# A change to a kernel

A Trainium2 kernel in raw Bass. Each change is traced through the code before it is run; then its result is given, and at the end why.

## The inputs

From the reference program:

~~~python
kernel_name = 'mk_xattn_seq_d2_seqx_r8_81db83'
~~~

The reference program's inputs, by name, type and shape:

~~~text
x: float32 [64, 64, 256]
ctx_2048: float32 [64, 64, 256]
mask_1x1xSxS2_fc1: float32 [1, 1, 64, 64]
mask_Bx1xSxS2_ff1: float32 [64, 1, 64, 64]
L0_xattn_ln1_s: float32 [256]
L0_xattn_ln1_b: float32 [256]
L0_xattn_w_qkv: float32 [256, 768]
L0_xattn_b_qkv: float32 [768]
L0_xattn_w_ao: float32 [256, 256]
L0_xattn_b_ao: float32 [256]
L0_xattn_ln2_s: float32 [256]
L0_xattn_ln2_b: float32 [256]
L0_xattn_w_q: float32 [256, 256]
L0_xattn_b_q: float32 [256]
L0_xattn_w_kv: float32 [256, 512]
L0_xattn_b_kv: float32 [512]
L0_xattn_w_co: float32 [256, 256]
L0_xattn_b_co: float32 [256]
L0_xattn_ln3_s: float32 [256]
L0_xattn_ln3_b: float32 [256]
L0_xattn_w1: float32 [256, 1024]
L0_xattn_b1: float32 [1024]
L0_xattn_w2: float32 [1024, 256]
L0_xattn_b2: float32 [256]
L1_xattn_ln1_w: float32 [256]
L1_xattn_ln1_b: float32 [256]
L1_xattn_ln2_w: float32 [256]
L1_xattn_ln2_b: float32 [256]
L1_xattn_maa_x: float32 [256]
L1_xattn_maa_w1: float32 [256, 160]
L1_xattn_maa_w2: float32 [5, 32, 256]
L1_xattn_maa_stack: float32 [1, 5, 256]
L1_xattn_time_decay: float32 [256]
L1_xattn_td_w1: float32 [256, 64]
L1_xattn_td_w2: float32 [64, 256]
L1_xattn_u: float32 [32, 8, 1]
L1_xattn_Wr: float32 [256, 256]
L1_xattn_Wk: float32 [256, 256]
L1_xattn_Wv: float32 [256, 256]
L1_xattn_Wg: float32 [256, 256]
L1_xattn_Wo: float32 [256, 256]
L1_xattn_gn_w: float32 [256]
L1_xattn_gn_b: float32 [256]
L1_xattn_ffn_maa_k: float32 [256]
L1_xattn_ffn_maa_r: float32 [256]
L1_xattn_Wfk: float32 [256, 256]
L1_xattn_Wfr: float32 [256, 256]
L1_xattn_Wfv: float32 [256, 256]
~~~

## The kernel

This version passes the check below. Parts that the changes do not touch are left out, as marked.

~~~python
import concourse.bass as bass
from concourse import mybir
from contextlib import ExitStack
import numpy as np
FP32 = mybir.dt.float32
ALU = mybir.AluOpType
ACT = mybir.ActivationFunctionType
AX = mybir.AxisListType
B, S, C = 64, 64, 256
P = 128
HALVES = C // P
TILES = B * S // P
# ... lines 13 to 22 left out
RH, RS = 32, 8
HPH = RH // HALVES
DM, DD, NMIX = 32, 64, 5
COLS = {}
for _name, _n in (("ln1_s", 2), ("ln1_b", 2), ("b_q_self", 2), ("b_k_self", 2), ("b_v_self", 2),
# ... lines 28 to 32 left out
    COLS[_name] = (sum(n for _, n in COLS.values()), _n)
NCOLS = sum(n for _, n in COLS.values())
# ... lines 35 to 40 left out
def semaphores(nc, ctx, *names):
    return [ctx.enter_context(nc.semaphore(n)) for n in names]
def col(core, name, i):
    return core.cols[:, COLS[name][0] + i:COLS[name][0] + i + 1]
def load_phase(core, dram):
    nc = core.nc
    whole = {name: (core.weights[name][:, :], dram[name]) for name in (*FIRST_WEIGHTS, *SECOND_WEIGHTS)}
    bias_rows = [(core.rows[:, n, :], dram["rows"][n:n + 1, :].partition_broadcast(P)) for n in range(3)]
    loads = {
        "self": [(core.cols[:, :], dram["cols"]), (core.ident[:, :], dram["ident"]), whole["w_qkv"],
                 (core.parity[:, :], dram["parity"]), (core.self_mask[:, :], dram["self_mask"]), *bias_rows,
                 whole["w_ao"]],
# ... lines 53 to 62 stand in the diff
        [prepared] = semaphores(nc, ctx, "prepared")
        x_loaded = semaphores(nc, ctx, *(f"x_part{i}_loaded" for i in range(parts)))
        block = ctx.enter_context(nc.Block())
        n = TILES // parts
        @block.sync
        def _(sp):
# ... lines 69 to 77 stand in the diff
                act.dma_start(dst, src).then_inc(core.loaded["self"], 16)
        @block.gpsimd
        def _(pool):
# ... lines 81 to 92 stand in the diff
                dve.wait_ge(x_loaded[i], 16)
# ... lines 94 to 99 stand in the diff
        step, var_ready, std_ready = semaphores(nc, ctx, f"{name}_step", f"{name}_var_ready", f"{name}_std_ready")
        block = ctx.enter_context(nc.Block())
        st = core.stats[:, :].rearrange("p (t s) -> p t s", s=6)
        mean_even, m2_even, mean_odd, m2_odd = (st[:, :, i] for i in (1, 2, 4, 5))
        a, b, c = (core.norm_tmp[:, i, :] for i in range(3))
        if phase:
            @block.sync
            def _(sp):
                sp.wait_ge(core.loaded[phase], core.load_counts[phase])
        @block.vector
        def _(dve):
            nc.vector.tensor_tensor(a, m2_even, m2_odd, ALU.add)
            nc.vector.tensor_tensor(b, mean_even, mean_odd, ALU.subtract)
            nc.vector.tensor_tensor(core.neg_mean[:, :], mean_even, mean_odd, ALU.add).then_inc(step, 1)
            dve.wait_ge(step, 1)
            nc.vector.tensor_tensor(b, b, b, ALU.mult).then_inc(step, 1)
            dve.wait_ge(step, 2)
            nc.vector.tensor_scalar(b, b, 0.25, None, ALU.mult).then_inc(step, 1)
            dve.wait_ge(step, 3)
            nc.vector.scalar_tensor_tensor(out=c, in0=a, scalar=1.0 / C, in1=b, op0=ALU.mult,
                                           op1=ALU.add).then_inc(var_ready, 1)
            dve.wait_ge(std_ready, 1)
            nc.vector.reciprocal(core.rstd[:, :], a).then_inc(step, 1)
            dve.wait_ge(step, 4)
            nc.vector.scalar_tensor_tensor(out=core.neg_mean[:, :], in0=core.neg_mean[:, :], scalar=-0.5,
                                           in1=core.rstd[:, :], op0=ALU.mult, op1=ALU.mult)
        @block.scalar
        def _(act):
            act.wait_ge(var_ready, 1)
            nc.scalar.activation(a, c, ACT.Sqrt, bias=core.eps[:, :]).then_inc(std_ready, 1)
def attention_phase(core, cross):
    nc = core.nc
    kind = "cross" if cross else "self"
    n = int(cross)
    ln_s, ln_b = ("ln2_s", "ln2_b") if cross else ("ln1_s", "ln1_b")
    wq, q0 = (core.w["w_q"], 0) if cross else (core.w["w_qkv"], 0)
    wk, k0 = (core.w["w_kv"], 0) if cross else (core.w["w_qkv"], C)
    wv, v0 = (core.w["w_kv"], C) if cross else (core.w["w_qkv"], 2 * C)
    wo = core.w["w_co"] if cross else core.w["w_ao"]
    with ExitStack() as ctx:
        def sb(name, shape):
            return ctx.enter_context(nc.sbuf_tensor(f"{kind}_{name}", shape, FP32))
# ... lines 142 to 153 left out
        encT = sb("encT", [P, HALVES, P]) if cross else None
        kvT = encT if cross else lnT
        tr, qk, vv, proj = (core.banks[i] for i in (0, 1, 2, 7))
        tr, trh = tr[:, 0:C], tr[:, C:2 * C]
# ... lines 158 to 163 left out
        [prepared] = semaphores(nc, ctx, f"{kind}_prepared")
        (xn_ready, xnT_ready, ln_ready, qk_ready, v_ready, q_copied, v_copied, scores_ready, masked, biased, max_ready,
         shifted, probs_ready, probsT_ready, probsT_copied, out_ready, recip_ready, heads_ready, headsT_ready,
         headsT_copied, proj_ready, x_ready, bias_added, enc_loaded, k_copied, k_spread_pool,
         k_spread_act) = semaphores(nc, ctx, *(f"{kind}_{s}" for s in names))
        block = ctx.enter_context(nc.Block())
        def there(t):
            return not isinstance(t, int) or t < TILES
        if cross:
            @block.sync
            def _(sp):
                def load(t):
                    sp.dma_start(encT[:, :, :], core.dram["enc"][:, :, ds(t, P)]).then_inc(enc_loaded, 16)
                load(0)
# ... lines 178 to 183 stand in the diff
                last = eng.tensor_tensor(
                    k_heads[rows, :, 2 * g:2 * g + 2, :],
                    kT[rows, :, :].unsqueeze(2).to_broadcast([32, HALVES * BPT, 2, S]),
                    core.parity[rows, :].unsqueeze(1).unsqueeze(3).to_broadcast([32, HALVES * BPT, 2, S]), ALU.mult)
            return last
        @block.gpsimd
        def _(pool):
            def add_bias(t):
                pool.wait_ge(xn_ready, t + 1)
                if later(t):
                    pool.wait_ge(k_spread_pool, t)
                xt = core.x[:, ds(t, C)]
                nc.gpsimd.tensor_tensor(xt, xt, core.rows[:, n, :], ALU.add).then_inc(bias_added, 1)
            def spread(t):
                pool.wait_ge(bias_added, t + 1)
                pool.wait_ge(k_copied, t + 1)
                spread_keys(nc.gpsimd, POOL_GROUPS).then_inc(k_spread_pool, 1)
            add_bias(0)
            spread(0)
            with pool.Fori(1, TILES) as t:
                add_bias(t)
                spread(t)
        @block.tensor
        def _(pe):
            def transpose_in(t):
# ... lines 209 to 213 left out
                for half in range(HALVES):
                    last = nc.tensor.transpose(tr[:, half * P:(half + 1) * P], xn[:, half * P:(half + 1) * P],
                                               core.ident[:, :])
                last.then_inc(xnT_ready, 1)
            def project_qk(t):
                pe.wait_ge(ln_ready, t + 1)
                if cross:
                    pe.wait_ge(enc_loaded, 16 * t + 16)
                for dst, w, c0, src in ((0, wq, q0, lnT), (HALVES, wk, k0, kvT)):
                    for half in range(HALVES):
                        for kb in range(HALVES):
                            last = nc.tensor.matmul(
                                qk[:, (dst + half) * P:(dst + half + 1) * P],
                                w[:, kb, c0 + half * P:c0 + (half + 1) * P], src[:, kb, :],
                                start=(kb == 0), stop=(kb == HALVES - 1))
                last.then_inc(qk_ready, 1)
            def project_v(t):
                if later(t):
                    pe.wait_ge(v_copied, t)
                for kb in range(HALVES):
                    last = nc.tensor.matmul(vv[:, 0:C], kvT[:, kb, :], wv[:, kb, v0:v0 + C],
                                            start=(kb == 0), stop=(kb == HALVES - 1))
# ... lines 236 to 276 left out
            def project_out(t):
# ... lines 278 to 280 left out
                for kb in range(HALVES):
                    last = nc.tensor.matmul(proj[:, 0:C], headsT[:, kb, :], wo[:, kb, :],
                                            start=(kb == 0), stop=(kb == HALVES - 1))
# ... lines 284 to 316 left out
        def _(act):
# ... lines 318 to 347 left out
            def spread(t, g):
                act.wait_ge(k_copied, t + 1)
                rows = slice(32 * g, 32 * (g + 1))
# ... lines 351 to 410 left out
            act.wait_ge(prepared, 1)
# ... lines 412 to 428 left out
        def _(dve):
# ... lines 430 to 452 left out
            def divide(t):
                dve.wait_ge(out_ready, t + 1)
                for b in range(BPT):
                    rows = slice(b * S, (b + 1) * S)
# ... lines 457 to 462 left out
                for b in range(BPT):
                    rows = slice(b * S, (b + 1) * S)
# ... lines 465 to 485 left out
            nc.vector.tensor_scalar_mul(core.q_bias[:, n, :], core.cols[:, b_q:b_q + 2], HD ** -0.5).then_inc(prepared, 1)
            mask, bias = (core.cross_mask, core.cross_bias) if cross else (core.self_mask, core.self_bias)
            nc.vector.tensor_scalar(bias[:, :], mask[:, :], -1.0, MASKED, ALU.add, ALU.mult).then_inc(prepared, 1)
            dve.wait_ge(prepared, 2)
# ... lines 490 to 496 left out
def gelu_phase(core):
    nc = core.nc
    n4 = 4
    runs, hidden = TILES // n4, F1 // P
    w1, w2 = core.w["w1"], core.w["w2"]
    with ExitStack() as ctx:
        def sb(name, shape):
            return ctx.enter_context(nc.sbuf_tensor(f"gelu_{name}", shape, FP32))
# ... lines 505 to 507 left out
        tr = core.banks[0:2]
# ... lines 509 to 511 left out
        (xn_ready, xnT_ready, ln_ready, up_ready, gelu_ready, down_ready, x_ready,
         bias_added) = semaphores(nc, ctx, *(f"gelu_{s}" for s in names))
        block = ctx.enter_context(nc.Block())
        @block.gpsimd
        def _(pool):
            with pool.Fori(0, runs) as s:
                pool.wait_ge(xn_ready, s + 1)
                xs = core.x[:, ds(s, n4 * C)].rearrange("p (j c) -> p j c", j=n4)
                nc.gpsimd.tensor_tensor(xs, xs, core.rows[:, 2, :].unsqueeze(1).to_broadcast([P, n4, C]),
                                        ALU.add).then_inc(bias_added, 1)
        @block.tensor
        def _(pe):
            def transpose(s):
# ... lines 525 to 527 left out
                for half in range(HALVES):
                    for j in range(n4):
                        last = nc.tensor.transpose(tr[half][:, j * P:(j + 1) * P],
                                                   xn[:, j, half * P:(half + 1) * P], core.ident[:, :])
                last.then_inc(xnT_ready, 1)
            def up(s):
                pe.wait_ge(ln_ready, s + 1)
                for h in range(hidden):
                    if h >= len(up_banks) or later(s):
                        pe.wait_ge(gelu_ready, s * hidden + h + 1 - len(up_banks))
                    for kb in range(HALVES):
                        last = nc.tensor.matmul(up_banks[h % len(up_banks)], w1[:, kb, h * P:(h + 1) * P],
                                                lnT[:, kb, :], start=(kb == 0), stop=(kb == HALVES - 1))
                    last.then_inc(up_ready, 1)
            def down(s):
# ... lines 543 to 545 left out
                for j in range(n4):
                    for h in range(hidden):
                        last = nc.tensor.matmul(down_banks[j // 2][:, (j % 2) * C:(j % 2 + 1) * C],
                                                hT[:, h, j * P:(j + 1) * P], w2[:, h, :],
# ... lines 550 to 562 left out
        @block.scalar
        def _(act):
            def copy_in(s):
                act.wait_ge(xnT_ready, s + 1)
                for half in range(HALVES):
                    last = nc.scalar.activation(lnT[:, half, :], tr[half], ACT.Identity,
                                                scale=col(core, "ln3_s", half), bias=col(core, "ln3_b", half))
                last.then_inc(ln_ready, 1)
            def gelus(s):
                if later(s):
                    act.wait_ge(down_ready, 2 * s)
                for h in range(hidden):
                    act.wait_ge(up_ready, s * hidden + h + 1)
                    nc.scalar.activation(hT[:, h, :], up_banks[h % len(up_banks)], ACT.Gelu_apprx_tanh,
                                         bias=col(core, "b1", h)).then_inc(gelu_ready, 1)
            copy_in(0)
            gelus(0)
            copy_in(1)
            with act.Fori(1, runs - 1) as s:
                gelus(s)
                copy_in(s + 1)
            gelus(runs - 1)
        @block.vector
        def _(dve):
            def normalise(s):
                if later(s):
                    dve.wait_ge(xnT_ready, s)
                for j in range(n4):
                    t = s * n4 + j
                    last = nc.vector.tensor_scalar(xn[:, j, :], core.x[:, ds(t, C)], core.rstd[:, ds(t, 1)],
                                                   core.neg_mean[:, ds(t, 1)], ALU.mult, ALU.add)
                last.then_inc(xn_ready, 1)
            def add_residual(s):
                for j in range(n4):
                    t = s * n4 + j
                    if j % 2 == 0:
                        dve.wait_ge(down_ready, 2 * s + j // 2 + 1)
                    if j == 0:
                        dve.wait_ge(bias_added, s + 1)
                    xt = core.x[:, ds(t, C)]
                    nc.vector.tensor_tensor(xt, down_banks[j // 2][:, (j % 2) * C:(j % 2 + 1) * C], xt,
                                            ALU.add).then_inc(x_ready, 1)
                for j in range(n4):
                    t = s * n4 + j
                    dve.wait_ge(x_ready, t + 1)
                    nc.vector.bn_stats(core.stats[:, ds(t, 6)], core.x[:, ds(t, C)])
            normalise(0)
            normalise(1)
            add_residual(0)
            with dve.Fori(1, runs - 1) as s:
                normalise(s + 1)
                add_residual(s)
            add_residual(runs - 1)
MIX = (1, 0, 3, 2, 4)
NW, NK, NR, NV, NG = range(NMIX)
CH = 2
RT = CH * P
# ... lines 620 to 629 left out
def recurrence_phase(core):
    nc = core.nc
    w = core.w
    with ExitStack() as ctx:
        def sb(name, shape):
            return ctx.enter_context(nc.sbuf_tensor(f"rec_{name}", shape, FP32))
        xn = sb("xn", [P, CH, C])
# ... lines 637 to 646 stand in the diff
        rT = sb("rT", [P, 2, HALVES, RT])
        vT = sb("vT", [P, 2, HALVES, RT])
        wT = sb("wT", [P, 2, HALVES * RB, S])
        bonus = sb("bonus", [P, HALVES, RT])
# ... lines 651 to 654 left out
        o_sq = sb("o_sq", [P, CH * C])
        mean = sb("mean", [P, CH * RH])
        tr, small = core.banks[0], core.banks[1]
        mix_banks, proj_banks = core.banks[2:4], core.banks[4:6]
        v_bank, o_bank = core.banks[6], core.banks[7]
        names = ("xn_ready xnT_ready xa_ready u_ready sx_ready xin_ready mixer_ready mixer_tanh mix_ready mixed_ready "
# ... lines 661 to 666 stand in the diff
         bonus_ready, bonus_sum_ready, vj_ready, kv_ready, slot_ready, scanned, read_ready, pool_read_ready, summed,
         o_bonus, o_ready, mean_ready, o_stored, sq_ready, var_stored) = (sem[n] for n in names)
        block = ctx.enter_context(nc.Block())
        def bodies(eng, body):
# ... lines 671 to 677 left out
        @block.gpsimd
        def _(pool):
# ... lines 680 to 694 left out
            def mix(s, m):
# ... lines 696 to 698 left out
                nc.gpsimd.tensor_tensor(
                    xm[:, m % 2, :, :].rearrange("p h (b t) -> p (h b) t", t=S),
                    mixed[:, m % 2, :, :].rearrange("p h (b t) -> p (h b) t", t=S),
                    xa[:, :, :, 1:S + 1].rearrange("p h b t -> p (h b) t"), ALU.add).then_inc(xm_ready, 1)
            def read(s, u, n):
                pool.wait_ge(scanned, s * GROUPS_R + n + 1)
                half, _ = group(n)
# ... lines 706 to 708 left out
            def body(s, u, more, _):
# ... lines 710 to 721 left out
        @block.tensor
        def _(pe):
            def transpose(s):
# ... lines 725 to 727 left out
                for half in range(HALVES):
                    for c in range(CH):
                        a = half * RT + c * P
                        last = nc.tensor.transpose(tr[:, a:a + P], xn[:, c, half * P:(half + 1) * P], core.ident[:, :])
                last.then_inc(xnT_ready, 1)
            def mixer(s):
                pe.wait_ge(xin_ready, s + 1)
                if later(s - 2):
                    pe.wait_ge(o_stored, s - 2)
                for kb in range(HALVES):
# ... lines 738 to 745 stand in the diff
                    pe.wait_ge(mixer_tanh, s + 1)
# ... lines 747 to 757 stand in the diff
                if m == NW:
                    pe.wait_ge(xa_ready, s + 1)
# ... lines 760 to 767 stand in the diff
                bank = proj_banks[m % 2]
                if later(s) and m == NK:
                    pe.wait_ge(copied, s * 3)
# ... lines 771 to 774 left out
                for half in range(HALVES):
                    for kb in range(HALVES):
                        last = nc.tensor.matmul(bank[:, half * RT:(half + 1) * RT], w[name][:, kb, half * P:(half + 1) * P],
                                                xm[:, m % 2, kb, :], start=(kb == 0), stop=(kb == HALVES - 1))
                last.then_inc(proj_ready, 1)
# ... lines 780 to 787 stand in the diff
                pe.wait_ge(u_ready, 1)
                if more:
                    pe.wait_ge(xa_ready, s + 2)
                else:
                    pe.wait_ge(decay_expd, s + 1)
                for half in range(HALVES):
                    last = nc.tensor.matmul(tr[:, 0:RT], u_sum[:, half, :], bonus[:, half, :],
                                            start=(half == 0), stop=(half == HALVES - 1))
                last.then_inc(bonus_sum_ready, 1)
            def transpose_out(s, tanhs):
                pe.wait_ge(o_ready, s + 1)
                pe.wait_ge(mixer_tanh, tanhs)
                for c in range(CH):
                    for jq in range(HALVES):
                        a = c * C + jq * P
                        last = nc.tensor.transpose(small[:, a:a + P], o[:, jq * RT + c * P:jq * RT + (c + 1) * P],
# ... lines 804 to 816 left out
            def sum_heads(s, q):
# ... lines 818 to 825 left out
                for jl in range(JQ):
                    rows = slice(jl * RH, (jl + 1) * RH)
                    states = st[:, q * JQ // JG + jl // JG, jl % JG, :, :].rearrange("p b t -> p (b t)")
                    last = nc.tensor.matmul(o_bank[rows, jq * RT:(jq + 1) * RT], core.head_sum[:, half, 0:RH], states,
# ... lines 830 to 870 left out
        @block.scalar
        def _(act):
            def normalise(s):
                if later(s):
                    act.wait_ge(xnT_ready, s)
                for c in range(CH):
                    t = s * CH + c
# ... lines 878 to 880 left out
            def copy_in(s):
# ... lines 882 to 884 left out
                for half in range(HALVES):
                    last = nc.scalar.activation(xa[:, half, :, 1:S + 1],
                                                tr[:, half * RT:(half + 1) * RT].rearrange("p (b t) -> p b t", t=S),
                                                ACT.Identity, scale=col(core, "r_ln1_w", half),
                                                bias=col(core, "r_ln1_b", half))
                last = nc.scalar.activation(xa[:, :, :, 0], core.state_rows[:, 1, :, ds(s, RB)], ACT.Copy)
                last.then_inc(xa_ready, 1)
# ... lines 892 to 903 stand in the diff
                    nc.scalar.activation(kT[:, u, :, :, :].rearrange("p h b t -> p (h b t)"), bank,
                                         ACT.Copy).then_inc(copied, 1)
                else:
                    dst = rT if m == NR else vT
                    nc.scalar.activation(dst[:, u, :, :].rearrange("p h t -> p (h t)"), bank, ACT.Copy).then_inc(copied, 1)
            def decay(s, u):
                act.wait_ge(decay_ready, s + 1)
                for half in range(HALVES):
                    last = nc.scalar.activation(decay_exp[:, half * RB:(half + 1) * RB, :].rearrange("p b t -> p (b t)"),
                                                tr[:, half * RT:(half + 1) * RT], ACT.Exp,
# ... lines 914 to 917 left out
            def square(s):
# ... lines 919 to 921 left out
                nc.scalar.activation(o_sq[:, :], core.o[:, ds(s, CH * C)], ACT.Square).then_inc(sq_ready, 1)
# ... lines 923 to 938 left out
                elif later(s - 1):
                    square(s - 2)
                if more2:
                    copy_in(s + 2)
# ... lines 943 to 948 stand in the diff
            bodies(act, body)
            square(RUNS - 2)
            square(RUNS - 1)
        @block.vector
        def _(dve):
            def mixer_input(s):
# ... lines 955 to 957 left out
                for half in range(HALVES):
                    last = nc.vector.scalar_tensor_tensor(
                        out=xin[:, half, :].rearrange("p (b t) -> p b t", t=S), in0=sx[:, half, :, :],
                        scalar=col(core, "maa_x", half), in1=xa[:, half, :, 1:S + 1], op0=ALU.mult, op1=ALU.add)
                last.then_inc(xin_ready, 1)
            def mix(s, m):
# ... lines 964 to 966 left out
                for half in range(HALVES):
                    last = nc.vector.scalar_tensor_tensor(
                        out=mixed[:, m % 2, half, :], in0=mix_banks[m % 2][:, half * RT:(half + 1) * RT],
# ... lines 970 to 1002 left out
            def add_bonus(s, u):
                dve.wait_ge(bonus_sum_ready, s + 1)
                nc.vector.tensor_tensor(bonus_v[:, :, :], vT[:, u, :, :],
                                        tr[:, 0:RT].unsqueeze(1).to_broadcast([P, HALVES, RT]),
# ... lines 1007 to 1014 left out
            def centre(s):
                dve.wait_ge(oT_ready, s + 1)
                nc.vector.tensor_reduce(out=mean[:, :].rearrange("p (c h) -> p c h", c=CH),
                                        in_=small.rearrange("p (c j h) -> p c h j", c=CH, j=RS),
                                        op=ALU.add, axis=AX.X).then_inc(mean_ready, 1)
                dve.wait_ge(mean_ready, s + 1)
                for c in range(CH):
                    last = nc.vector.scalar_tensor_tensor(
                        out=core.o[:, ds(s * CH + c, C)].rearrange("p (j h) -> p j h", j=RS),
                        in0=mean[:, c * RH:(c + 1) * RH].unsqueeze(1).to_broadcast([P, RS, RH]), scalar=-1.0 / RS,
                        in1=small[:, c * C:(c + 1) * C].rearrange("p (j h) -> p j h", j=RS), op0=ALU.mult, op1=ALU.add)
                last.then_inc(o_stored, 1)
            def sum_squares(s):
                dve.wait_ge(sq_ready, s + 1)
                nc.vector.tensor_reduce(out=core.var[:, ds(s, CH * RH)].rearrange("p (c h) -> p c h", c=CH),
                                        in_=o_sq[:, :].rearrange("p (c j h) -> p c h j", c=CH, j=RS),
                                        op=ALU.add, axis=AX.X).then_inc(var_stored, 1)
            def body(s, u, more, more2):
                if later(s):
                    add_up(s - 1)
                for n in range(GROUPS_R):
# ... lines 1036 to 1041 left out
                        mix(s + 1, n - 2)
                    if n == 1:
                        gate(s)
                    if n == 6 and later(s - 1):
# ... lines 1046 to 1051 stand in the diff
                                               ALU.mult)
            last.then_inc(u_ready, 1)
            mixer_input(0)
            for m in range(NMIX):
# ... lines 1056 to 1071 left out
def gate_phase(core):
    nc = core.nc
    with ExitStack() as ctx:
        def sb(name, shape):
            return ctx.enter_context(nc.sbuf_tensor(f"gate_{name}", shape, FP32))
        rstd = sb("rstd", [P, TILES * RH])
        on = sb("on", [P, 2, CH * C])
        onT = sb("onT", [P, 2, HALVES * RT])
        yT = sb("yT", [P, 2, HALVES * RT])
        tr, proj = core.banks[0:2], core.banks[2:4]
        (std_ready, rstd_ready, on_ready, onT_ready, onT_copied, y_ready, proj_ready, x_ready) = semaphores(
            nc, ctx, *(f"gate_{s}" for s in ("std_ready", "rstd_ready", "on_ready", "onT_ready", "onT_copied",
                                             "y_ready", "proj_ready", "x_ready")))
        block = ctx.enter_context(nc.Block())
        @block.gpsimd
        def _(pool):
            def scale(s, u):
                pool.wait_ge(rstd_ready, s + 1)
                if later(s - 1):
                    pool.wait_ge(onT_ready, s - 1)
                heads = rstd[:, ds(s, CH * RH)].rearrange("p (c h) -> p c h", c=CH)
                nc.gpsimd.tensor_tensor(on[:, u, :].rearrange("p (c j h) -> p c j h", c=CH, j=RS),
                                        core.o[:, ds(s, CH * C)].rearrange("p (c j h) -> p c j h", c=CH, j=RS),
                                        heads.unsqueeze(2).to_broadcast([P, CH, RS, RH]), ALU.mult).then_inc(on_ready, 1)
            run_pairs(pool, scale)
        @block.tensor
        def _(pe):
            def transpose(s, u):
                pe.wait_ge(on_ready, s + 1)
                if later(s - 1):
                    pe.wait_ge(onT_copied, s - 1)
                for half in range(HALVES):
                    for c in range(CH):
                        a = half * RT + c * P
                        last = nc.tensor.transpose(tr[u][:, a:a + P], on[:, u, c * C + half * P:c * C + (half + 1) * P],
                                                   core.ident[:, :])
                last.then_inc(onT_ready, 1)
            def project(s, u):
                pe.wait_ge(y_ready, s + 1)
                if later(s - 1):
                    pe.wait_ge(x_ready, s - 1)
                for c in range(CH):
                    for kb in range(HALVES):
                        a = kb * RT + c * P
                        last = nc.tensor.matmul(proj[u][:, c * C:(c + 1) * C], yT[:, u, a:a + P], core.w["WoT"][:, kb, :],
                                                start=(kb == 0), stop=(kb == HALVES - 1))
                last.then_inc(proj_ready, 1)
            def body(s, u):
                if run_there(s + 2):
                    transpose(s + 2, u)
                project(s, u)
            transpose(0, 0)
            transpose(1, 1)
            run_pairs(pe, body)
        @block.scalar
        def _(act):
            def copy(s, u):
                act.wait_ge(onT_ready, s + 1)
                if later(s - 1):
                    act.wait_ge(y_ready, s - 1)
                for half in range(HALVES):
                    last = nc.scalar.activation(onT[:, u, half * RT:(half + 1) * RT],
                                                tr[u][:, half * RT:(half + 1) * RT],
                                                ACT.Identity, scale=col(core, "gn_w", half), bias=col(core, "gn_b", half))
                last.then_inc(onT_copied, 1)
            nc.scalar.activation(rstd[:, :], core.var[:, :], ACT.Sqrt, scale=1.0 / RS,
                                 bias=core.eps[:, :]).then_inc(std_ready, 1)
            run_pairs(act, copy)
        @block.vector
        def _(dve):
            def invert(s):
                std = rstd[:, ds(s, CH * RH)]
# ... lines 1144 to 1151 left out
            def add_residual(s, u):
                dve.wait_ge(proj_ready, s + 1)
                xs = core.x[:, ds(s, CH * C)]
                nc.vector.tensor_tensor(xs, proj[u], xs, ALU.add).then_inc(x_ready, 1)
            def make_stats(s):
                dve.wait_ge(x_ready, s + 1)
                for c in range(CH):
                    t = s * CH + c
# ... lines 1160 to 1176 left out
def channel_phase(core, out):
    nc = core.nc
    w = core.w
    with ExitStack() as ctx:
        def sb(name, shape):
            return ctx.enter_context(nc.sbuf_tensor(f"ch_{name}", shape, FP32))
# ... lines 1183 to 1189 left out
        tr, key, recept, value = (core.banks[2 * i:2 * i + 2] for i in range(4))
        names = ("xn_ready xnT_ready xc_ready first_slot sx_ready mixed_ready key_ready relu_ready kk_ready recept_ready "
                 "rr_ready value_ready rv_ready out_ready stored").split()
        (xn_ready, xnT_ready, xc_ready, first_slot, sx_ready, mixed_ready, key_ready, relu_ready, kk_ready, recept_ready,
         rr_ready, value_ready, rv_ready, out_ready, stored) = semaphores(nc, ctx, *(f"ch_{n}" for n in names))
        block = ctx.enter_context(nc.Block())
        @block.sync
        def _(sp):
            with sp.Fori(0, RUNS) as s:
                sp.wait_ge(out_ready, s + 1)
                sp.dma_start(out[:, ds(s, CH * C)], core.x[:, ds(s, CH * C)]).then_inc(stored, 16)
            sp.wait_ge(stored, 16 * RUNS)
        @block.gpsimd
        def _(pool):
            def square(s, u):
                pool.wait_ge(relu_ready, s + 1)
                if later(s):
                    pool.wait_ge(kk_ready, s)
                if later(s - 1):
                    pool.wait_ge(value_ready, s - 1)
                nc.gpsimd.tensor_tensor(kk[:, u, :], relu[:, u, :], relu[:, u, :], ALU.mult).then_inc(kk_ready, 1)
            run_pairs(pool, square)
        @block.tensor
        def _(pe):
# ... lines 1214 to 1233 left out
            def receptances(s, u):
                if later(s - 1):
                    pe.wait_ge(rr_ready, s - 1)
                for c in range(CH):
                    for kb in range(HALVES):
                        last = nc.tensor.matmul(recept[u][:, c * C:(c + 1) * C], xr[:, u, kb, c * P:(c + 1) * P],
                                                w["WfrT"][:, kb, :], start=(kb == 0), stop=(kb == HALVES - 1))
                last.then_inc(recept_ready, 1)
            def values(s, u):
# ... lines 1243 to 1245 left out
                for c in range(CH):
                    for kb in range(HALVES):
                        a = kb * RT + c * P
                        last = nc.tensor.matmul(value[u][:, c * C:(c + 1) * C], kk[:, u, a:a + P],
                                                w["WfvT"][:, kb, :], start=(kb == 0), stop=(kb == HALVES - 1))
# ... lines 1251 to 1264 left out
        @block.scalar
        def _(act):
            def copy_in(s, u):
                act.wait_ge(xnT_ready, s + 1)
                if later(s - 1):
                    act.wait_ge(mixed_ready, s - 1)
                for half in range(HALVES):
                    last = nc.scalar.activation(xc[:, u, half, :, 1:S + 1],
                                                tr[u][:, half * RT:(half + 1) * RT].rearrange("p (b t) -> p b t", t=S),
                                                ACT.Identity, scale=col(core, "r_ln2_w", half),
                                                bias=col(core, "r_ln2_b", half))
                last.then_inc(xc_ready, 1)
            def nonlinear(s, u):
                act.wait_ge(key_ready, s + 1)
                if later(s - 1):
                    act.wait_ge(kk_ready, s - 1)
                nc.scalar.activation(relu[:, u, :], key[u], ACT.Relu).then_inc(relu_ready, 1)
                act.wait_ge(recept_ready, s + 1)
                if later(s - 1):
                    act.wait_ge(out_ready, s - 1)
                nc.scalar.activation(rr[:, u, :], recept[u], ACT.Sigmoid).then_inc(rr_ready, 1)
            def body(s, u):
                if run_there(s + 2):
                    copy_in(s + 2, u)
                if run_there(s + 1):
                    nonlinear(s + 1, 1 - u)
            copy_in(0, 0)
            copy_in(1, 1)
            nonlinear(0, 0)
            run_pairs(act, body)
        @block.vector
        def _(dve):
            def normalise(s, u):
                if later(s - 1):
                    dve.wait_ge(xnT_ready, s - 1)
                for c in range(CH):
                    t = s * CH + c
# ... lines 1302 to 1304 left out
            def shift(s, u):
                nc.vector.tensor_copy(xc[:, u, :, :, 0], core.state_rows[:, 0, :, ds(s, RB)]).then_inc(first_slot, 1)
# ... lines 1307 to 1316 left out
                for half in range(HALVES):
                    for dst, name in ((xk, "ffn_maa_k"), (xr, "ffn_maa_r")):
                        last = nc.vector.scalar_tensor_tensor(
                            out=dst[:, u, half, :].rearrange("p (b t) -> p b t", t=S), in0=sx[:, half, :, :],
                            scalar=col(core, name, half), in1=xc[:, u, half, :, 1:S + 1], op0=ALU.mult, op1=ALU.add)
                last.then_inc(mixed_ready, 1)
            def finish(s, u):
# ... lines 1324 to 1327 left out
                xs = core.x[:, ds(s, CH * C)]
# ... lines 1329 to 1343 left out
FIRST_WEIGHTS = {"w_qkv": (2, 3 * C), "w_ao": (2, C), "w_q": (2, C), "w_kv": (2, 2 * C), "w_co": (2, C),
                 "w1": (2, F1), "w2": (8, C)}
SECOND_WEIGHTS = {"maa_w1": (2, NMIX * DM), "td_w1": (2, DD), "WrT": (2, C), "WkT": (2, C), "WvT": (2, C),
                  "WgT": (2, C), "WoT": (2, C), "WfkT": (2, C), "WfrT": (2, C), "WfvT": (2, C)}
def build(nc, dram, out):
    core = Core()
    core.nc, core.dram = nc, dram
    with ExitStack() as ctx:
        def sb(name, shape, scope=ctx):
            return scope.enter_context(nc.sbuf_tensor(name, shape, FP32))
        def weights(table, scope):
            for k, (kb, n) in table.items():
                core.weights[k] = sb(k, [P, kb * n], scope)
                core.w[k] = core.weights[k][:, :].rearrange("p (k n) -> p k n", k=kb)
        core.weights, core.w = {}, {}
        core.x = sb("x", [P, TILES * C])
        core.cols = sb("cols", [P, NCOLS])
        core.ident = sb("ident", [P, P])
        core.stats = sb("stats", [P, TILES * 6])
        core.norm_tmp = sb("norm_tmp", [P, 3, TILES])
        core.neg_mean = sb("neg_mean", [P, TILES])
        core.rstd = sb("rstd", [P, TILES])
        core.eps = sb("eps", [P, 1])
        core.psum = ctx.enter_context(nc.psum_tensor("psum", [P, 8 * 512], FP32))
# ... lines 1368 to 1375 stand in the diff
        phases = ("self", "cross", "gelu", "recurrent")
        core.loaded = dict(zip(phases, semaphores(nc, ctx, *(f"{phase}_weights_loaded" for phase in phases))))
        with ExitStack() as first:
            core.rows = sb("rows", [P, 3, C], first)
# ... lines 1380 to 1388 left out
            load_phase(core, dram)
            norm_phase(core, "norm1", "self")
            attention_phase(core, False)
            norm_phase(core, "norm2", "cross")
            attention_phase(core, True)
            norm_phase(core, "norm3", "gelu")
            gelu_phase(core)
        core.o = sb("o", [P, TILES * C])
        core.gate = sb("gate", [P, TILES * C])
        core.var = sb("var", [P, TILES * RH])
        norm_phase(core, "norm4", "recurrent")
# ... lines 1400 to 1403 left out
def lay_out(inputs):
# ... lines 1405 to 1410 left out
    def rows(w):
# ... lines 1412 to 1422 left out
    ctx = a["ctx_2048"]
    p = np.arange(P)
    out = {
        "x": rows(a["x"].reshape(B * S, C)),
        "cols": np.ascontiguousarray(np.concatenate([per_channel(vectors[k]) for k in COLS], axis=1)),
        "rows": np.ascontiguousarray(np.stack([a[L0 + "b_ao"], a[L0 + "b_co"], a[L0 + "b2"]])),
        "enc": np.ascontiguousarray(ctx.reshape(B * S, HALVES, P).transpose(2, 1, 0)),
        "cross_mask": rows(a["mask_Bx1xSxS2_ff1"].reshape(B * S, S)),
# ... lines 1431 to 1439 left out
    out["maa_w2"] = np.ascontiguousarray(a[L1 + "maa_w2"].reshape(NMIX * DM, C))
    out["td_w2"] = np.ascontiguousarray(a[L1 + "td_w2"])
    out["state_rows"] = np.ascontiguousarray(ctx[:, 0:2, :].reshape(B, 2, HALVES, P).transpose(3, 1, 2, 0))
    out["state0"] = np.ascontiguousarray(
        ctx[:, 2:2 + RS, :].reshape(B, HALVES, P, RS).transpose(2, 1, 3, 0).reshape(P, HALVES * RS, B))
    for k in FIRST_WEIGHTS:
        out[k] = rows(a[L0 + k])
    for k in SECOND_WEIGHTS:
# ... lines 1448 to 1450 left out
        out[k] = rows(by_value_column(w.T) if k == "WoT" else w.T) if k[0] == "W" else rows(w)
    return out
def kernel(**inputs):
# ... lines 1454 to 1457 left out
    dram = {k: nc.dram_tensor(f"in_{k}", v.shape, mybir.dt.from_np(v.dtype), kind="ExternalInput").ap()
            for k, v in arrays.items()}
    out = nc.dram_tensor("out", [P, TILES * C], FP32, kind="ExternalOutput").ap()
    build(nc, dram, out)
    result = run_bass_kernel_spmd(nc, [{f"in_{k}": v for k, v in arrays.items()}], core_ids=[0]).results[0]["out"]
    return np.ascontiguousarray(result.reshape(P, TILES, C).transpose(1, 0, 2).reshape(B, S, C))
~~~

## The check

Each version is built for the chip and then run in the instruction-level simulator with its race detector on. The run must end, and the outputs must be finite and agree with the reference within bounds. A version can fail by a data race, a semaphore race, a deadlock, NaN or inf, wrong values, a read of memory that it has not written, or a refusal by the build. The simulator fills memory that was never written with NaN and refuses most reads of bytes that still belong to an earlier tile.

## Change 1, to the kernel above

~~~diff
--- before.py
+++ after.py
@@ -53,10 +53,11 @@
         "cross": [(core.cross_mask[:, :], dram["cross_mask"]), whole["w_q"], whole["w_kv"], whole["w_co"]],
         "gelu": [whole["w1"], whole["w2"]],
         "recurrent": [(core.head_sum[:, :, :], dram["head_sum"]), (core.spread[:, :, :], dram["spread"]),
-                      (core.maa_w2a[:, :], dram["maa_w2"][0:P, :]), (core.maa_w2b[:, :], dram["maa_w2"][P:P + DM, :]),
-                      (core.td_w2[:, :], dram["td_w2"]), (core.state_rows[:, :, :, :], dram["state_rows"]),
+                      (core.maa_w2a[:, :], dram["maa_w2"][0:P, :]), *[(core.maa_w2b[c * DD:c * DD + DM, c, :], dram["maa_w2"][P:P + DM, :]) for c in range(CH)],
+                      *[(core.td_w2[c * DD:(c + 1) * DD, c, :], dram["td_w2"]) for c in range(CH)], (core.state_rows[:, :, :, :], dram["state_rows"]),
                       (core.state0[:, :, :], dram["state0"])] + [whole[name] for name in SECOND_WEIGHTS],
     }
+    core.loads = loads
     core.load_counts = {phase: 16 * len(group) for phase, group in loads.items()}
     with ExitStack() as ctx:
         parts = 4
@@ -69,9 +70,6 @@
             for i in range(parts):
                 cols = slice(i * n * C, (i + 1) * n * C)
                 sp.dma_start(core.x[:, cols], dram["x"][:, cols]).then_inc(x_loaded[i], 16)
-            for phase in ("cross", "gelu", "recurrent"):
-                for dst, src in loads[phase]:
-                    sp.dma_start(dst, src).then_inc(core.loaded[phase], 16)
         @block.scalar
         def _(act):
             for dst, src in loads["self"]:
@@ -81,12 +79,14 @@
             nc.gpsimd.memset(core.vpad[:, :, :], 0.0).then_inc(prepared, 1)
             nc.gpsimd.memset(core.eps[:, :], EPS).then_inc(prepared, 1)
             nc.gpsimd.memset(core.k_heads[:, :, :, :], 0.0).then_inc(prepared, 1)
-            pool.wait_ge(prepared, 3)
+            nc.gpsimd.memset(core.maa_w2b[:, :, :], 0.0).then_inc(prepared, 1)
+            nc.gpsimd.memset(core.td_w2[:, :, :], 0.0).then_inc(prepared, 1)
+            pool.wait_ge(prepared, 5)
             for e in range(2):
                 for b in range(BPT):
                     a = b * PW + 2 * HD + e
                     nc.gpsimd.memset(core.vpad[e * S:(e + 1) * S, :, a:a + 1], 1.0).then_inc(prepared, 1)
-            pool.wait_ge(prepared, 7)
+            pool.wait_ge(prepared, 9)
         @block.vector
         def _(dve):
             for i in range(parts):
@@ -94,6 +94,10 @@
                 with dve.Fori(i * n // 4, (i + 1) * n // 4) as r:
                     for j in range(4):
                         nc.vector.bn_stats(core.stats[:, ds(4 * r + j, 6)], core.x[:, ds(4 * r + j, C)])
+def load_later(core, sp):
+    for phase in ("cross", "gelu", "recurrent"):
+        for dst, src in core.loads[phase]:
+            sp.dma_start(dst, src).then_inc(core.loaded[phase], 16)
 def norm_phase(core, name, phase=None):
     nc = core.nc
     with ExitStack() as ctx:
@@ -178,6 +182,10 @@
                 with sp.Fori(1, TILES) as t:
                     sp.wait_ge(v_ready, t)
                     load(t)
+        else:
+            @block.sync
+            def _(sp):
+                load_later(core, sp)
         def spread_keys(eng, groups):
             for g in groups:
                 rows = slice(32 * g, 32 * (g + 1))
@@ -637,10 +645,11 @@
         xa = sb("xa", [P, HALVES, RB, S + 1])
         sx = sb("sx", [P, HALVES, RB, S])
         xin = sb("xin", [P, HALVES, RT])
-        mixer_a, mixer_b = sb("mixer_a", [P, RT]), sb("mixer_b", [DM, RT])
+        mixer_a = sb("mixer_a", [P, RT])
+        mixer_b = sb("mixer_b", [P, P])
         mixed = sb("mixed", [P, 2, HALVES, RT])
         xm = sb("xm", [P, 2, HALVES, RT])
-        decay_in = sb("decay_in", [DD, RT])
+        decay_in = sb("decay_in", [P, P])
         decay_exp = sb("decay_exp", [P, HALVES * RB, S])
         gate_tanh = sb("gate_tanh", [P, HALVES * RT])
         kT = sb("kT", [P, 2, HALVES, RB, S])
@@ -661,6 +670,7 @@
                  "xm_ready decay_ready decay_tanh proj_ready copied gate_ready gate_done decay_expd w_ready oT_ready "
                  "bonus_ready bonus_sum_ready vj_ready kv_ready slot_ready scanned read_ready pool_read_ready summed "
                  "o_bonus o_ready mean_ready o_stored sq_ready var_stored").split()
+        [mixer_cleared] = semaphores(nc, ctx, "rec_mixer_cleared")
         sem = dict(zip(names, semaphores(nc, ctx, *(f"rec_{n}" for n in names))))
         (xn_ready, xnT_ready, xa_ready, u_ready, sx_ready, xin_ready, mixer_ready, mixer_tanh, mix_ready, mixed_ready,
          xm_ready, decay_ready, decay_tanh, proj_ready, copied, gate_ready, gate_done, decay_expd, w_ready, oT_ready,
@@ -738,8 +748,9 @@
                     nc.tensor.matmul(small[:, 0:RT], w["maa_w1"][:, kb, 0:P], xin[:, kb, :],
                                      start=(kb == 0), stop=(kb == HALVES - 1))
                 for kb in range(HALVES):
-                    last = nc.tensor.matmul(small[0:DM, RT:2 * RT], w["maa_w1"][:, kb, P:P + DM], xin[:, kb, :],
-                                            start=(kb == 0), stop=(kb == HALVES - 1))
+                    for c in range(CH):
+                        last = nc.tensor.matmul(small[c * DD:c * DD + DM, RT:RT + P], w["maa_w1"][:, kb, P:P + DM],
+                                                xin[:, kb, c * P:(c + 1) * P], start=(kb == 0), stop=(kb == HALVES - 1))
                 last.then_inc(mixer_ready, 1)
             def mix(s, m):
                 if m == 0:
@@ -747,11 +758,16 @@
                 if later(s) or m >= 2:
                     pe.wait_ge(mixed_ready, s * NMIX + m - 1)
                 f = MIX[m]
-                rows = slice(f * DM, (f + 1) * DM) if f < 4 else slice(0, DM)
-                w2, x = (core.maa_w2a, mixer_a) if f < 4 else (core.maa_w2b, mixer_b)
-                for half in range(HALVES):
-                    last = nc.tensor.matmul(mix_banks[m % 2][:, half * RT:(half + 1) * RT],
-                                            w2[rows, half * P:(half + 1) * P], x[rows, :], start=True, stop=True)
+                for half in range(HALVES):
+                    out = mix_banks[m % 2][:, half * RT:(half + 1) * RT]
+                    if f < 4:
+                        rows = slice(f * DM, (f + 1) * DM)
+                        last = nc.tensor.matmul(out, core.maa_w2a[rows, half * P:(half + 1) * P], mixer_a[rows, :],
+                                                start=True, stop=True)
+                        continue
+                    for c in range(CH):
+                        last = nc.tensor.matmul(out[:, c * P:(c + 1) * P], core.maa_w2b[:, c, half * P:(half + 1) * P],
+                                                mixer_b[:, :], start=True, stop=True)
                 last.then_inc(mix_ready, 1)
             def project(s, m):
                 pe.wait_ge(xm_ready, s * NMIX + m + 1)
@@ -760,8 +776,10 @@
                     if later(s):
                         pe.wait_ge(o_bonus, s)
                     for kb in range(HALVES):
-                        last = nc.tensor.matmul(tr[0:DD, 0:RT], w["td_w1"][:, kb, :], xm[:, m % 2, kb, :],
-                                                start=(kb == 0), stop=(kb == HALVES - 1))
+                        for c in range(CH):
+                            last = nc.tensor.matmul(tr[c * DD:(c + 1) * DD, 0:P], w["td_w1"][:, kb, :],
+                                                    xm[:, m % 2, kb, c * P:(c + 1) * P],
+                                                    start=(kb == 0), stop=(kb == HALVES - 1))
                     last.then_inc(proj_ready, 1)
                     return
                 name = {NK: "WkT", NR: "WrT", NV: "WvT", NG: "WgT"}[m]
@@ -780,8 +798,10 @@
             def decay(s):
                 pe.wait_ge(decay_tanh, s + 1)
                 for half in range(HALVES):
-                    last = nc.tensor.matmul(tr[:, half * RT:(half + 1) * RT],
-                                            core.td_w2[:, half * P:(half + 1) * P], decay_in[:, :], start=True, stop=True)
+                    for c in range(CH):
+                        a = half * RT + c * P
+                        last = nc.tensor.matmul(tr[:, a:a + P], core.td_w2[:, c, half * P:(half + 1) * P],
+                                                decay_in[:, :], start=True, stop=True)
                 last.then_inc(decay_ready, 1)
             def bonus_sums(s, more):
                 pe.wait_ge(bonus_ready, s + 1)
@@ -892,12 +912,15 @@
             def mixer(s):
                 act.wait_ge(mixer_ready, s + 1)
                 nc.scalar.activation(mixer_a[:, :], small[:, 0:RT], ACT.Tanh)
-                nc.scalar.activation(mixer_b[:, :], small[0:DM, RT:2 * RT], ACT.Tanh).then_inc(mixer_tanh, 1)
+                for c in range(CH):
+                    rows = slice(c * DD, c * DD + DM)
+                    last = nc.scalar.activation(mixer_b[rows, :], small[rows, RT:RT + P], ACT.Tanh)
+                last.then_inc(mixer_tanh, 1)
             def copy(s, u, m):
                 act.wait_ge(proj_ready, s * NMIX + m + 1)
                 bank = proj_banks[m % 2]
                 if m == NW:
-                    nc.scalar.activation(decay_in[:, :], tr[0:DD, 0:RT], ACT.Tanh).then_inc(decay_tanh, 1)
+                    nc.scalar.activation(decay_in[:, :], tr[:, 0:P], ACT.Tanh).then_inc(decay_tanh, 1)
                 elif m == NG:
                     nc.scalar.activation(gate_tanh[:, :], bank, ACT.Tanh, scale=0.5).then_inc(gate_ready, 1)
                 elif m == NK:
@@ -943,6 +966,7 @@
             normalise(0)
             copy_in(0)
             normalise(1)
+            act.wait_ge(mixer_cleared, 1)
             mixer(0)
             projections(0, 0, 0)
             copy_in(1)
@@ -1046,6 +1070,7 @@
                         sum_squares(s - 2)
                     if n == 7 and later(s):
                         centre(s - 1)
+            nc.vector.memset(mixer_b[:, :], 0.0).then_inc(mixer_cleared, 1)
             nc.vector.memset(wT[:, :, :, 0], 0.0)
             for half in range(HALVES):
                 last = nc.vector.tensor_scalar(u_sum[:, half, :], core.head_sum[:, half, :], col(core, "u", half), None,
@@ -1368,8 +1393,8 @@
         core.banks = [core.psum[:, i * 512:(i + 1) * 512] for i in range(8)]
         core.head_sum = sb("head_sum", [P, HALVES, P])
         core.spread = sb("spread", [P, RS, P])
-        core.maa_w2a, core.maa_w2b = sb("maa_w2a", [P, C]), sb("maa_w2b", [DM, C])
-        core.td_w2 = sb("td_w2", [DD, C])
+        core.maa_w2a, core.maa_w2b = sb("maa_w2a", [P, C]), sb("maa_w2b", [P, CH, C])
+        core.td_w2 = sb("td_w2", [P, CH, C])
         core.state_rows = sb("state_rows", [P, 2, HALVES, B])
         core.state0 = sb("state0", [P, HALVES * RS, B])
         weights(SECOND_WEIGHTS, ctx)
~~~

### Trace

1. Inventory, in diff order.
 - Load lists: `maa_w2b` and `td_w2` each get two DMAs, one per `c`. `loads` is kept on `core`.
 - SP in `load_phase` loses the "cross", "gelu" and "recurrent" loads.
 - Pool gains two memsets, and its waits go 3→5 and 7→9.
 - `load_later` is new and is called by SP in the self attention block.
 - `mixer_b` and `decay_in` become [P, P]. Semaphore `mixer_cleared` is new.
 - PE `mixer`, `mix`, `project` (NW) and `decay` are reshaped, touching banks `small`, `mix_banks` and `tr`.
 - ACT `mixer` and `copy` are reshaped, and ACT gains a wait before `mixer(0)`.
 - DVE gains one memset.
 - `maa_w2b` and `td_w2` become [P, CH, C].

2. Do the load shapes and names hold? `CH * P = RT` with `CH = 2` is a module global, and `load_phase` reads `CH` only at call time. For c=0 the destination is `maa_w2b[0:32, 0, :]`, and for c=1 it is `[64:96, 1, :]`. The source `[128:160, :]` is [32, 256] both times. `td_w2` goes to rows 0:64 at c=0 and 64:128 at c=1, from [64, 256]. The partition sits in dim 0 and the last dim is contiguous, as the DMA rules ask.

3. Are the counts right? `16 * len(group)` is computed from the expanded list. For "recurrent" that is 2+1+2+2+1+1 = 9 plus 10 weights, so 19 DMAs and 304. `load_later` issues exactly the items of that list, each with 16. The wait needs the full total, so DMAs sharing the semaphore cannot satisfy it early.

4. Pool counts. Five memsets give 5. The loops over e (2) and b (BPT = P/S = 2) give four more, hence 9. `wait_ge(prepared, 5)` covers the `vpad` memset before the ones are written, even across Q7 cores. `wait_ge(prepared, 9)` needs every memset done, and no one else increments that semaphore. Both constants are reachable and tight.

5. Can a late memset overwrite a loaded weight? The memsets of `maa_w2b` and `td_w2` finish before Pool passes 9, inside the load block. The DMAs into the same bytes are now issued from the self attention block, after the load and norm1 blocks. Had the loads stayed in `load_phase` they would have raced; the move prevents it. It rests on a block's end joining the engines, which the printed code also uses: norm reads `core.stats` without any semaphore.

6. What of the waits belonging to the removed loads? norm2 waits `core.loaded["cross"]`, norm3 "gelu", norm4 "recurrent", all after the self attention block. norm1 waits only for "self", which ACT still issues. Self attention picks `w_qkv`, `w_ao`, `self_mask`; nothing printed there reads a later buffer. The SP body has no wait, so no cycle arises. The `else` pairs with `if cross:`, so cross attention keeps its own SP body.

7. PE `mixer(s)`. After `small[:, 0:256]` closes its group, the order is kb=0 c=0 to rows 0:32, kb=0 c=1 to rows 64:96, then kb=1 for both, columns 256:384. Does the c=1 `start` wipe c=0's partial sum? The Trainium skill's PSUM page bounds a `first_mm` clear to the bank times the quadrants written: quadrant 0 for c=0, quadrant 2 for c=1. They are disjoint, so kb=1 adds in each. The c=0 `start` also clears bits over the finished `small[:, 0:256]` group, but not data, and nothing adds to it any more. Output starts 0 and 64 are legal column tiles. K=128, M=32, N=128 match `xin[:, kb, c*P:(c+1)*P]`.

8. ACT `mixer`. It reads `small[0:32, 256:384]` and `small[64:96, 256:384]`, exactly the written rows. Outputs start at the same partitions 0 and 64. ACT is FIFO and `last.then_inc(mixer_tanh, 1)` sits on the third activation, so both halves and `mixer_a` precede it. In `transpose_out` PE overwrites `small` only after `mixer_tanh`, and the next `mixer` follows the `mixer_tanh` wait of `mix` in PE order, with the `o_stored` wait unchanged.

9. Who writes `mixer_b` rows 32:64 and 96:128? DVE `memset(mixer_b)` increments `mixer_cleared`; ACT waits for 1 before `mixer(0)`. ACT's writes therefore follow the zeros, and PE's first read follows `mixer_tanh`. The wait for `mixer_tanh` that `mix` at m=0 needs stands in partly unseen context, but printed context has `pe.wait_ge(mixer_tanh, s + 1)`. DVE issues the memset before `mixer_input(0)`, with no wait in front, so ACT cannot stall on it. Later trips write only rows 0:32 and 64:96, leaving zeros intact.

10. PE `mix` at m=4, f=4, bank 0. For half=0: c=0 writes columns 0:128, c=1 128:256; half=1 writes 256:384 and 384:512. Weight slice c=0 is nonzero only on rows 0:32, which hold tokens 0:128; slice c=1 only on rows 64:96, tokens 128:256. Other products are zero times finite tanh or cleared bytes, so no NaN arises. Each matmul is a lone `start=True, stop=True`, so clearing bits costs nothing. For f=0..3 the operands equal the old ones, and `continue` leaves `last` set. Overwriting `mixer_b` for s+1 needs `mixer_ready` s+2, an increment that PE reaches in order after its earlier `mix` reads.

11. `project(s, NW)`. c=0 writes `tr[0:64, 0:128]` (quadrants 0,1), c=1 `tr[64:128, 0:128]` (quadrants 2,3), interleaved over kb; the clears again stay apart. Rows 64:128 are new to this writer. Can an earlier reader still be there? `copy_in`, `add_bonus` and the Exp all read all 128 partitions of `tr`, columns 0:256 included, so `xa_ready` and `o_bonus` guard the new rows along with the old ones. For the Exp, its guard lies in order partly left out and unchanged; it would already have covered rows 0:64 at those columns.

12. ACT copies `tr[:, 0:P]` into `decay_in` [128, 128]; every element is written by PE first. `decay(s)` waits `decay_tanh`, then writes columns 0:128, 128:256, 256:384, 384:512. With c=1, `td_w2` rows 64:128 meet `decay_in` rows 64:128, tokens 128:256. The last matmul carries `decay_ready`. The values agree with the old [64, 256] form.

13. Space. In the first scope growth is 2048 bytes per partition; in the recurrence it is 2048 - 512 - 512 = 1024. The full total cannot be formed from printed lines, and the growth is small. `maa_w2b` and `td_w2`, the targets of the new DMAs and of Pool's new memsets, are allocated before `load_phase`, outside the `first` scope. One semaphore is added.

14. Weighing. No fault is established. The riskiest new accesses are K=128 reads of the padded operands. They are closed by `act.wait_ge(mixer_cleared, 1)` for `mixer_b` and by `pool.wait_ge(prepared, 9)` with the moved loads for the weights. The interleaved groups in `small` and `tr` rest on quadrant-wise clearing. What remains is the unseen space total and left-out waits. The forecast is a pass.

Verdict before the run: it passes the check (chance of passing: 90 in 100).

### Result

The version passed the check.

## Why change 1 passed

A near version failed with a data race:

~~~text
PsumBankConflict: PSUM bank conflict (core 0): PE WRITE(psum) and the earlier PE WRITE(psum) both use PSUM bank 2, partitions 0-31, and nothing orders them: the earlier instruction is PE instruction #2783 and engine PE is only synchronized with PE instructions through #2772. PSUM collision: two Tensor Engine matmuls from different row tiles (stationary operands at SBUF partitions 0 and 64, tiling mode 32x128) write the same PSUM bank quadrant (partitions 0-127 and 0-127) without ordering. The PE array runs different row tiles of one tiling mode concurrently; on trn2 this is NRT error 1004 (PSUM_COLLISION) at 4 or more fp32 columns per matmul and silently wrong sums at 1-2 columns.
[cut]
~~~

From that version to this one:

~~~diff
--- before.py
+++ after.py
@@ -54,6 +54,6 @@
         "gelu": [whole["w1"], whole["w2"]],
         "recurrent": [(core.head_sum[:, :, :], dram["head_sum"]), (core.spread[:, :, :], dram["spread"]),
-                      (core.maa_w2a[:, :], dram["maa_w2"][0:P, :]), *[(core.maa_w2b[c * DD:c * DD + DM, :], dram["maa_w2"][P:P + DM, :]) for c in range(CH)],
-                      *[(core.td_w2[c * DD:(c + 1) * DD, :], dram["td_w2"]) for c in range(CH)], (core.state_rows[:, :, :, :], dram["state_rows"]),
+                      (core.maa_w2a[:, :], dram["maa_w2"][0:P, :]), *[(core.maa_w2b[c * DD:c * DD + DM, c, :], dram["maa_w2"][P:P + DM, :]) for c in range(CH)],
+                      *[(core.td_w2[c * DD:(c + 1) * DD, c, :], dram["td_w2"]) for c in range(CH)], (core.state_rows[:, :, :, :], dram["state_rows"]),
                       (core.state0[:, :, :], dram["state0"])] + [whole[name] for name in SECOND_WEIGHTS],
     }
@@ -80,10 +80,12 @@
             nc.gpsimd.memset(core.eps[:, :], EPS).then_inc(prepared, 1)
             nc.gpsimd.memset(core.k_heads[:, :, :, :], 0.0).then_inc(prepared, 1)
-            pool.wait_ge(prepared, 3)
+            nc.gpsimd.memset(core.maa_w2b[:, :, :], 0.0).then_inc(prepared, 1)
+            nc.gpsimd.memset(core.td_w2[:, :, :], 0.0).then_inc(prepared, 1)
+            pool.wait_ge(prepared, 5)
             for e in range(2):
                 for b in range(BPT):
                     a = b * PW + 2 * HD + e
                     nc.gpsimd.memset(core.vpad[e * S:(e + 1) * S, :, a:a + 1], 1.0).then_inc(prepared, 1)
-            pool.wait_ge(prepared, 7)
+            pool.wait_ge(prepared, 9)
         @block.vector
         def _(dve):
@@ -669,4 +671,5 @@
                  "bonus_ready bonus_sum_ready vj_ready kv_ready slot_ready scanned read_ready pool_read_ready summed "
                  "o_bonus o_ready mean_ready o_stored sq_ready var_stored").split()
+        [mixer_cleared] = semaphores(nc, ctx, "rec_mixer_cleared")
         sem = dict(zip(names, semaphores(nc, ctx, *(f"rec_{n}" for n in names))))
         (xn_ready, xnT_ready, xa_ready, u_ready, sx_ready, xin_ready, mixer_ready, mixer_tanh, mix_ready, mixed_ready,
@@ -764,7 +767,6 @@
                         continue
                     for c in range(CH):
-                        rows = slice(c * DD, c * DD + DM)
-                        last = nc.tensor.matmul(out[:, c * P:(c + 1) * P], core.maa_w2b[rows, half * P:(half + 1) * P],
-                                                mixer_b[rows, :], start=True, stop=True)
+                        last = nc.tensor.matmul(out[:, c * P:(c + 1) * P], core.maa_w2b[:, c, half * P:(half + 1) * P],
+                                                mixer_b[:, :], start=True, stop=True)
                 last.then_inc(mix_ready, 1)
             def project(s, m):
@@ -798,8 +800,7 @@
                 for half in range(HALVES):
                     for c in range(CH):
-                        rows = slice(c * DD, (c + 1) * DD)
                         a = half * RT + c * P
-                        last = nc.tensor.matmul(tr[:, a:a + P], core.td_w2[rows, half * P:(half + 1) * P],
-                                                decay_in[rows, :], start=True, stop=True)
+                        last = nc.tensor.matmul(tr[:, a:a + P], core.td_w2[:, c, half * P:(half + 1) * P],
+                                                decay_in[:, :], start=True, stop=True)
                 last.then_inc(decay_ready, 1)
             def bonus_sums(s, more):
@@ -966,4 +967,5 @@
             copy_in(0)
             normalise(1)
+            act.wait_ge(mixer_cleared, 1)
             mixer(0)
             projections(0, 0, 0)
@@ -1069,4 +1071,5 @@
                     if n == 7 and later(s):
                         centre(s - 1)
+            nc.vector.memset(mixer_b[:, :], 0.0).then_inc(mixer_cleared, 1)
             nc.vector.memset(wT[:, :, :, 0], 0.0)
             for half in range(HALVES):
@@ -1391,6 +1394,6 @@
         core.head_sum = sb("head_sum", [P, HALVES, P])
         core.spread = sb("spread", [P, RS, P])
-        core.maa_w2a, core.maa_w2b = sb("maa_w2a", [P, C]), sb("maa_w2b", [P, C])
-        core.td_w2 = sb("td_w2", [P, C])
+        core.maa_w2a, core.maa_w2b = sb("maa_w2a", [P, C]), sb("maa_w2b", [P, CH, C])
+        core.td_w2 = sb("td_w2", [P, CH, C])
         core.state_rows = sb("state_rows", [P, 2, HALVES, B])
         core.state0 = sb("state0", [P, HALVES * RS, B])
~~~

The place most easily broken is the pair of matmuls per half in `mix` at `f == 4` and in `decay`. Both pieces write all 128 partitions of one PSUM bank, with no wait between them.

In the near version their operands were `core.maa_w2b[rows, ...]` and `mixer_b[rows, :]`, with `rows = slice(c * DD, c * DD + DM)`. So c=0 starts at partition 0 and c=1 at partition 64, each with K=32 and M=128. The message gives those starts, tiling mode 32x128 and bank 2, which is `mix_banks[0]` at m=4. The pair is likely these two matmuls. Disjoint columns do not help.

The rule comes from the PSUM page and the message: different row tiles of one tiling mode may not write one bank quadrant unordered. `decay` had the same form with 64-row tiles in `tr`; that pair was not run to a report.

Here `core.maa_w2b[:, c, ...]` with `mixer_b[:, :]`, and `core.td_w2[:, c, ...]` with `decay_in[:, :]`, use all 128 rows, so there is one row tile. Zeros in the other rows keep the sums right: the Pool memsets before the loads, and the `mixer_b` memset held by `act.wait_ge(mixer_cleared, 1)`. The split outputs in `small` and `tr` of `mixer` and `project` are different column tiles, which the page allows in one bank.

On a chip. No chip run of this version is shown, and a pass in the simulator leaves that open.

The trace in hindsight. The forecast was right. Steps 9 and 10 carried most of it: full-row operands, rows cleared before the first read, products cancelled by zero. The trace never asked whether unordered matmuls into one bank use different row tiles; step 10 rested bank safety on the clearing of bits alone. The counts hold: 19 DMAs and 304, `prepared` at 5 and 9, growth 2048 and 1024 bytes. Step 5 rested on a block's end joining the engines. Steps 10 (PE order of `mix` and the next `mixer`), 11 (the Exp guard) and 13 (the space total) leaned on lines left out. The pass settles the first two for the simulator only.

To carry over. When a matmul is split into pieces whose operands start at different SBUF partitions with K below 128, check whether two pieces write the same PSUM bank and quadrant with no wait between them. If they are padded to full rows instead, check who zeroes the padding before the first read.
